# A change to a kernel

A Trainium2 kernel in Tile for eight cores. Each change is traced through the code before it is run; then its result is given, and at the end why.

## The inputs

From the reference program:

~~~python
kernel_name = 'mk_conv_preact_d1_conv_nchw384_624409'
_drawn_inputs = setup_float32
def setup_float32(seed: int = 0):
    np.random.seed(seed)
    _w = jnp.asarray
    def _rec_inputs():
        import jax
        import jax.numpy as jnp
        _gk = jax.random.key(0)
        x = -0.0001476 + 0.9999 * jax.random.normal(jax.random.fold_in(_gk, 1), (32, 384, 56, 56), jnp.float32)
        return x
    x = _rec_inputs()
    def _L0_conv_setup():
        import jax, jax.numpy as jnp
        import numpy as np
        B, C, H, W = (32, 384, 56, 56)
        key = jax.random.key(0)
        k1, k2, k3 = jax.random.split(key, 3)
        x = jax.random.normal(k1, (B, C, H, W), dtype=jnp.float32)
        weight = jax.random.normal(k2, (C, 1, H, 1), dtype=jnp.float32) * 0.02
        bias = jax.random.normal(k3, (C,), dtype=jnp.float32)
        return {'x': x, 'weight': weight, 'bias': bias}
    _L0_conv_all = _L0_conv_setup()
    _L0_conv_in = {k: v for k, v in _L0_conv_all.items() if k in ('weight', 'bias', )}
    del _L0_conv_all
    return {
        "x": x,
        "L0_conv_weight": _L0_conv_in["weight"],
        "L0_conv_bias": _L0_conv_in["bias"],
    }
def setup_float32(seed=0):
    import zlib
    import numpy as np
    out = dict(_drawn_inputs(seed))
    spreads = {}
    factors = {}
    for name, (base, spread) in spreads.items():
        noise = np.random.default_rng([zlib.crc32(name.encode()), seed]).standard_normal(out[name].shape)
        drawn = base * np.exp(spread * noise) if base else spread * noise
        out[name] = jnp.asarray(drawn.astype(out[name].dtype))
    for name, factor in factors.items():
        out[name] = (out[name] * factor).astype(out[name].dtype)
    return out
def setup_inputs():
    return {k: jnp.asarray(v).astype(jnp.bfloat16) for k, v in setup_float32(0).items()}
~~~

## The kernel

This version passes the check below.

~~~python
from concourse import mybir, bass
from concourse.libnrt import PhysicalAddress, logical_to_physical_core_id, get_dma_mask_from_physical
from concourse.masks import make_identity
NCORES = 8
B, C, H, W = 32, 384, 56, 56
F = H * W
CL = C // NCORES
GC = 12
NG = CL // GC
TPG = 3
WP = W // 2
S = 2
EPS = 1e-5
def input_shard_spec():
    ax = ("core_a", "core_b", "hbm")
    return {
        "x": (None, ax, None, None),
        "L0_conv_weight": (ax, None, None, None),
        "L0_conv_bias": (ax,),
    }
def kernel(tc, ins, outs):
    nc = tc.nc
    bf = mybir.dt.bfloat16
    f32 = mybir.dt.float32
    A = mybir.AluOpType
    AF = mybir.ActivationFunctionType
    PE, ACT, POOL, SP = (mybir.EngineType.PE, mybir.EngineType.Activation, mybir.EngineType.Pool, mybir.EngineType.SP)
    out = outs[0]
    x, wgt, bias = ins["x"], ins["L0_conv_weight"], ins["L0_conv_bias"]
    groups = [list(range(NCORES))]
    pid = nc.sync.partition_id()
    def x_rows(t, c0):
        return t[:, c0:c0 + 4].rearrange("b c h w -> c b (h w)")
    with (
        tc.sbuf_pool(name="const", bufs=1) as const,
        tc.sbuf_pool(name="xin", bufs=6) as xin,
        tc.sbuf_pool(name="work", bufs=2) as work,
        tc.sbuf_pool(name="small", bufs=4) as small,
        tc.psum_pool(name="pt", bufs=2) as ptp,
        tc.psum_pool(name="po", bufs=2) as pop,
        tc.psum_pool(name="ps", bufs=1) as psp,
        tc.tile_pool(name="dram", bufs=1, space=bass.MemoryType.DRAM) as dram,
    ):
        wd = dram.tile([CL, 2 * H], bf, name="wd")
        cblk = const.tile([2 * H, CL, 2 * H], bf, name="cblk")
        ident = const.tile([128, 128], bf, name="ident")
        sel = const.tile([128, 128], f32, name="sel")
        biasb = const.tile([128, CL // 4], bf, name="biasb")
        biasf = const.tile([128, CL // 4], f32, name="biasf")
        slots = [[const.tile([128, F], bf, name=f"slot{s}_{r}") for r in range(NCORES - 1)] for s in range(S)]
        def load_group(g):
            ts = []
            for t in range(TPG):
                xt = xin.tile([128, F], bf, name="xt")
                nc.sync.dma_start(out=xt[:], in_=x_rows(x, g * GC + 4 * t))
                ts.append(xt)
            return ts
        xts = {0: load_group(0)}
        wsrc = wgt[:, :, :, :].rearrange("c a h b -> c (a h b)")
        nc.scalar.dma_start(out=wd[:, 0:H], in_=wsrc)
        nc.scalar.dma_start(out=wd[:, H:2 * H], in_=wsrc)
        nc.gpsimd.memset(cblk[:], 0.0)
        wdap = wd[:, :]
        for w2 in range(2):
            win = bass.AP(wdap.tensor, wdap.offset + 1, [[1, H], [2 * H, CL], [1, H]])
            nc.scalar.dma_start(out=cblk[w2::2, :, w2 * H:(w2 + 1) * H], in_=win)
        for q in range(4):
            bsrc = bass.AP(bias[:].tensor, bias[:].offset + q, [[0, 32], [4, CL // 4], [1, 1]])
            nc.scalar.dma_start(out=biasb[32 * q:32 * q + 32, :].unsqueeze(2), in_=bsrc)
        nc.vector.tensor_copy(biasf[:], biasb[:])
        make_identity(nc, ident[:])
        selv = sel[:]
        nc.vector.memset(selv, 0.0)
        for d in range(-3, 4):
            nc.gpsimd.affine_select(out=selv, in_=selv, compare_op=A.not_equal, fill=1.0 / GC, base=32 * d,
                                    pattern=[[-1, 128]], channel_multiplier=1)
        for g in range(NG):
            xt3 = xts.pop(g)
            if g + 1 < NG:
                xts[g + 1] = load_group(g + 1)
            pst = psp.tile([128, 2], f32, name="pst")
            for t in range(TPG):
                bst = small.tile([128, 7, 6], f32, name="bst")
                for i in range(7):
                    nc.vector.bn_stats(out=bst[:, i, :], in_=xt3[t][:, i * 448:(i + 1) * 448])
                mv = small.tile([128, 2], f32, name="mv")
                nc.vector.bn_aggr(out=mv[:], in_=bst[:])
                nc.vector.scalar_tensor_tensor(out=mv[:, 1:2], in0=mv[:, 0:1], scalar=mv[:, 0:1], in1=mv[:, 1:2],
                                               op0=A.mult, op1=A.add)
                nc.tensor.matmul(pst[:], lhsT=sel[:], rhs=mv[:], start=(t == 0), stop=(t == TPG - 1))
            gm = small.tile([128, 2], f32, name="gm")
            nc.vector.tensor_copy(gm[:], pst[:])
            nv = small.tile([128, 1], f32, name="nv")
            nc.vector.scalar_tensor_tensor(out=nv[:], in0=gm[:, 0:1], scalar=gm[:, 0:1], in1=gm[:, 1:2],
                                           op0=A.mult, op1=A.subtract)
            va = small.tile([128, 1], f32, name="va")
            nc.vector.tensor_scalar(out=va[:], in0=nv[:], scalar1=-1.0, scalar2=0.0, op0=A.mult, op1=A.max)
            rstd = small.tile([128, 1], f32, name="rstd")
            nc.vector.tensor_scalar(out=va[:], in0=va[:], scalar1=EPS, scalar2=None, op0=A.add)
            sd = small.tile([128, 1], f32, name="sd")
            nc.scalar.activation(out=sd[:], in_=va[:], func=AF.Sqrt)
            nc.vector.reciprocal(out=rstd[:], in_=sd[:])
            for t in range(TPG):
                k = g * TPG + t
                xt = xt3[t]
                xn = work.tile([128, F], bf, name="xn")
                nc.vector.tensor_scalar(out=xn[:], in0=xt[:], scalar1=gm[:, 0:1], scalar2=rstd[:],
                                        op0=A.subtract, op1=A.mult)
                xnv = xn[:].rearrange("p (m w) -> p w m", w=WP)
                xT = work.tile([2 * H, WP, 128], bf, name="xT")
                for w0 in range(0, WP, 8):
                    nw = min(8, WP - w0)
                    pt = ptp.tile([2 * H, 8, 128], bf, name="pt")
                    for j in range(nw):
                        nc.tensor.transpose(pt[:, j, :], xnv[:, w0 + j, :], ident[:])
                    nc.scalar.copy(out=xT[:, w0:w0 + nw, :], in_=pt[:, 0:nw, :])
                ot = work.tile([128, F], bf, name="ot")
                otv = ot[:].rearrange("p (h v w) -> p h v w", v=2, w=WP)
                xv = xt[:].rearrange("p (h v w) -> p v w h", v=2, w=WP)
                for w0 in range(0, WP, 8):
                    nb = min(2, (WP - w0) // 4)
                    po = pop.tile([128, 2, 512], f32, name="po")
                    for bk in range(nb):
                        w1 = w0 + 4 * bk
                        pov = po[:, bk, 0:448].rearrange("p (v w h) -> p v w h", v=2, w=4)
                        nc.tensor.matmul(pov, lhsT=ident[:], rhs=xv[:, :, w1:w1 + 4, ::-1],
                                         start=True, stop=False, skip_group_check=True)
                        for j in range(4):
                            for q in range(4):
                                nc.tensor.matmul(pov[32 * q:32 * q + 32, :, j, :],
                                                 lhsT=xT[:, w1 + j, 32 * q:32 * q + 32],
                                                 rhs=cblk[:, 4 * k + q, :],
                                                 start=False, stop=(j == 3), skip_group_check=True,
                                                 tile_position=(0, 32 * q))
                        src = pov.rearrange("p v w h -> p h v w")[:, ::-1]
                        dst = otv[:, :, :, w1:w1 + 4]
                        if bk == 0:
                            nc.vector.tensor_scalar(out=dst, in0=src, scalar1=biasf[:, k:k + 1], scalar2=None, op0=A.add)
                        else:
                            nc.scalar.activation(out=dst, in_=src, func=AF.Identity, bias=biasf[:, k:k + 1], scale=1.0)
                sl = slots[k % S]
                with tc.collective(replica_groups=groups, shared_outs=[s[:] for s in sl], sems=1,
                                   stream=f"s{k % S}", alternate_barrier_sems=True) as cc:
                    (recv,) = cc.sems
                    for arm in tc.SwitchCoreId([POOL], n=128):
                        r = arm.logical % NCORES
                        base = arm.logical - r
                        tp = logical_to_physical_core_id(base)
                        ta = PhysicalAddress.from_phys(tp, node_id=arm.node_id_4)
                        if r:
                            cc.remote_dma(sl[r - 1][:], ot[:], remote_sem=recv, pid=ta.pnc, routing_id=ta.rid,
                                          dma_engine_mask=get_dma_mask_from_physical(arm.pa.phys, tp))
                        else:
                            cc.wait_entry_barrier(synchronizes=[])
                            n = sum(bin(get_dma_mask_from_physical(logical_to_physical_core_id(base + i), tp)).count("1")
                                    for i in range(1, NCORES))
                            cc.wait_inc(recv, n, acquire=[s[:] for s in sl])
                with tc.If(pid == 0):
                    nc.sync.dma_start(out=x_rows(out, 4 * k), in_=ot[:])
                    for r in range(1, NCORES):
                        nc.sync.dma_start(out=x_rows(out, r * CL + 4 * k), in_=sl[r - 1][:])
~~~

## The check

Each version is built for the chip and then run in the instruction-level simulator with its race detector on. The run must end, and the outputs must be finite and agree with the reference within bounds. A version can fail by a data race, a semaphore race, a deadlock, NaN or inf, wrong values, a read of memory that it has not written, or a refusal by the build. The simulator fills memory that was never written with NaN and refuses most reads of bytes that still belong to an earlier tile. Tile gives a tile its slot at its first write; tiles of one tag take their slots in the order in which the code first writes them, while other ready work may be reordered; a deadlock over slots is found when the kernel is built. The race detector takes semaphore waits and drains, with what follows from them, as order. Queue order serves between TensorE's matmuls and transposes, except in the row-tile case below; on another engine it does not order a compute instruction's write after an earlier compute instruction's read, whatever the distance. It also counts as data races, when nothing orders them, two engines on one PSUM bank and 32-partition quadrant, reads included; two matmuls from different row tiles of one tiling mode into one bank and quadrant; and two Pool instructions in which different Q7 cores both read or both write the same 16 partitions, the cores being counted from each operand's start partition. A wait on an engine's compute instruction covers its earlier compute instructions. Most reads of SBUF or PSUM bytes last written under another tensor's name are refused, padding included.

## Change 1, to the kernel above

~~~diff
--- before.py
+++ after.py
@@ -4,158 +4,257 @@
 NCORES = 8
 B, C, H, W = 32, 384, 56, 56
 F = H * W
-CL = C // NCORES
 GC = 12
-NG = CL // GC
 TPG = 3
 WP = W // 2
+FP = 128 * WP
 S = 2
 EPS = 1e-5
+CH = 392
+DVE_CH = (0, 1, 4, 5, 6)
+ACT_CH = ((2, 2), (7, 1))
+OFFS = (0, 8, 15, 22, 24)
+SENDERS = (tuple(range(1, 8)),) * 4 + ((6, 7),)
+NG = len(OFFS)
 def input_shard_spec():
-    ax = ("core_a", "core_b", "hbm")
-    return {
-        "x": (None, ax, None, None),
-        "L0_conv_weight": (ax, None, None, None),
-        "L0_conv_bias": (ax,),
-    }
+    return {}
 def kernel(tc, ins, outs):
     nc = tc.nc
     bf = mybir.dt.bfloat16
     f32 = mybir.dt.float32
     A = mybir.AluOpType
     AF = mybir.ActivationFunctionType
-    PE, ACT, POOL, SP = (mybir.EngineType.PE, mybir.EngineType.Activation, mybir.EngineType.Pool, mybir.EngineType.SP)
+    PE, ACT, DVE, POOL = (mybir.EngineType.PE, mybir.EngineType.Activation, mybir.EngineType.DVE, mybir.EngineType.Pool)
     out = outs[0]
     x, wgt, bias = ins["x"], ins["L0_conv_weight"], ins["L0_conv_bias"]
     groups = [list(range(NCORES))]
-    pid = nc.sync.partition_id()
-    def x_rows(t, c0):
-        return t[:, c0:c0 + 4].rearrange("b c h w -> c b (h w)")
+    pid = nc.sync.snap(nc.sync.partition_id(), min_val=0, max_val=NCORES - 1)
+    def rows(t, c0):
+        return t.rearrange("b c h w -> c b (h w)")
     with (
         tc.sbuf_pool(name="const", bufs=1) as const,
-        tc.sbuf_pool(name="xin", bufs=6) as xin,
+        tc.sbuf_pool(name="xin", bufs=1) as xin,
+        tc.sbuf_pool(name="otp", bufs=3) as otp,
         tc.sbuf_pool(name="work", bufs=2) as work,
         tc.sbuf_pool(name="small", bufs=4) as small,
-        tc.psum_pool(name="pt", bufs=2) as ptp,
-        tc.psum_pool(name="po", bufs=2) as pop,
+        tc.psum_pool(name="pt", bufs=3) as ptp,
+        tc.psum_pool(name="po", bufs=4) as pop,
         tc.psum_pool(name="ps", bufs=1) as psp,
         tc.tile_pool(name="dram", bufs=1, space=bass.MemoryType.DRAM) as dram,
     ):
-        wd = dram.tile([CL, 2 * H], bf, name="wd")
-        cblk = const.tile([2 * H, CL, 2 * H], bf, name="cblk")
+        wd = dram.tile([C, 2 * H], bf, name="wd")
+        cblks = [const.tile([2 * H, GC, 2 * H], bf, name=f"cblk{i}") for i in range(2)]
+        xns = [const.tile([128, FP], bf, name=f"xn{i}") for i in range(2)]
         ident = const.tile([128, 128], bf, name="ident")
         sel = const.tile([128, 128], f32, name="sel")
-        biasb = const.tile([128, CL // 4], bf, name="biasb")
-        biasf = const.tile([128, CL // 4], f32, name="biasf")
+        selb = const.tile([128, 128], f32, name="selb")
+        selq = const.tile([4, 128], bf, name="selq")
+        epst = const.tile([128, 1], f32, name="epst")
+        junk = const.tile([128, 2 * CH], bf, name="junk")
+        biasq = const.tile([4, NG * TPG], bf, name="biasq")
+        biasf = const.tile([128, NG * TPG], f32, name="biasf")
         slots = [[const.tile([128, F], bf, name=f"slot{s}_{r}") for r in range(NCORES - 1)] for s in range(S)]
-        def load_group(g):
-            ts = []
-            for t in range(TPG):
-                xt = xin.tile([128, F], bf, name="xt")
-                nc.sync.dma_start(out=xt[:], in_=x_rows(x, g * GC + 4 * t))
-                ts.append(xt)
-            return ts
-        xts = {0: load_group(0)}
+        xfix = [xin.tile([128, F], bf, name=f"xt{i}") for i in range(6)]
+        xts = {}
+        def load_tile(g, t, parts=1):
+            xt = xfix[(g * TPG + t) % 6]
+            src = x[:, bass.ds(pid * GC + (OFFS[g] * GC + 4 * t), 4)].rearrange("b c h w -> c b (h w)")
+            n = F // parts
+            for i in range(parts):
+                nc.sync.dma_start(out=xt[:, i * n:(i + 1) * n], in_=src[:, :, i * n:(i + 1) * n])
+            xts[g * TPG + t] = xt
+        def load_par(g):
+            cb = cblks[g % 2]
+            v = wd[bass.ds(pid * GC + OFFS[g] * GC, GC), 1:1 + H]
+            for w2 in range(2):
+                win = bass.AP(v.tensor, v.offset, [[1, H], [2 * H, GC], [1, H]])
+                nc.sync.dma_start(out=cb[w2::2, :, w2 * H:(w2 + 1) * H], in_=win)
+            bsrc = bias[bass.ds(pid * GC + OFFS[g] * GC, GC)].rearrange("(t q) -> q t", q=4).unsqueeze(2)
+            nc.sync.dma_start(out=biasq[:, g * TPG:(g + 1) * TPG].unsqueeze(2), in_=bsrc)
+        for t in range(TPG):
+            load_tile(0, t, parts=2)
         wsrc = wgt[:, :, :, :].rearrange("c a h b -> c (a h b)")
         nc.scalar.dma_start(out=wd[:, 0:H], in_=wsrc)
         nc.scalar.dma_start(out=wd[:, H:2 * H], in_=wsrc)
-        nc.gpsimd.memset(cblk[:], 0.0)
-        wdap = wd[:, :]
-        for w2 in range(2):
-            win = bass.AP(wdap.tensor, wdap.offset + 1, [[1, H], [2 * H, CL], [1, H]])
-            nc.scalar.dma_start(out=cblk[w2::2, :, w2 * H:(w2 + 1) * H], in_=win)
-        for q in range(4):
-            bsrc = bass.AP(bias[:].tensor, bias[:].offset + q, [[0, 32], [4, CL // 4], [1, 1]])
-            nc.scalar.dma_start(out=biasb[32 * q:32 * q + 32, :].unsqueeze(2), in_=bsrc)
-        nc.vector.tensor_copy(biasf[:], biasb[:])
+        for cb in cblks:
+            nc.vector.memset(cb[:], 0.0)
+        for xn in xns:
+            nc.vector.memset(xn[:, F:], 0.0)
+        nc.vector.memset(biasq[:], 0.0)
+        nc.vector.memset(epst[:], EPS)
+        nc.vector.memset(sel[:], 0.0)
+        nc.vector.memset(selq[:], 1.0)
         make_identity(nc, ident[:])
-        selv = sel[:]
-        nc.vector.memset(selv, 0.0)
         for d in range(-3, 4):
-            nc.gpsimd.affine_select(out=selv, in_=selv, compare_op=A.not_equal, fill=1.0 / GC, base=32 * d,
-                                    pattern=[[-1, 128]], channel_multiplier=1)
-        for g in range(NG):
-            xt3 = xts.pop(g)
-            if g + 1 < NG:
-                xts[g + 1] = load_group(g + 1)
-            pst = psp.tile([128, 2], f32, name="pst")
-            for t in range(TPG):
-                bst = small.tile([128, 7, 6], f32, name="bst")
-                for i in range(7):
-                    nc.vector.bn_stats(out=bst[:, i, :], in_=xt3[t][:, i * 448:(i + 1) * 448])
-                mv = small.tile([128, 2], f32, name="mv")
-                nc.vector.bn_aggr(out=mv[:], in_=bst[:])
-                nc.vector.scalar_tensor_tensor(out=mv[:, 1:2], in0=mv[:, 0:1], scalar=mv[:, 0:1], in1=mv[:, 1:2],
-                                               op0=A.mult, op1=A.add)
-                nc.tensor.matmul(pst[:], lhsT=sel[:], rhs=mv[:], start=(t == 0), stop=(t == TPG - 1))
+            nc.gpsimd.affine_select(out=sel[:], in_=sel[:], compare_op=A.not_equal, fill=len(DVE_CH) * CH / (F * GC),
+                                    base=32 * d, pattern=[[-1, 128]], channel_multiplier=1)
+        nc.gpsimd.affine_select(out=selq[:], in_=selq[:], compare_op=A.is_ge, fill=0.0, base=0,
+                                pattern=[[1, 128]], channel_multiplier=-32)
+        nc.gpsimd.affine_select(out=selq[:], in_=selq[:], compare_op=A.is_ge, fill=0.0, base=31,
+                                pattern=[[-1, 128]], channel_multiplier=32)
+        nc.gpsimd.tensor_scalar(out=selb[:], in0=sel[:], scalar1=1.0 / (len(DVE_CH) * CH), scalar2=None, op0=A.mult)
+        load_par(0)
+        for t in range(TPG):
+            load_tile(1, t)
+        load_par(1)
+        stats = {}
+        norm = {}
+        xTs = {}
+        def stat(g, t):
+            xt = xts[g * TPG + t]
+            bst = small.tile([128, len(DVE_CH), 6], f32, name="bst")
+            for i, c in enumerate(DVE_CH):
+                nc.vector.bn_stats(out=bst[:, i, :], in_=xt[:, c * CH:(c + 1) * CH])
+            acc = small.tile([128, 4], f32, name="acc")
+            for i, (c, n) in enumerate(ACT_CH):
+                src = xt[:, c * CH:(c + n) * CH]
+                nc.scalar.activation(out=junk[:, 0:n * CH], in_=src, func=AF.Identity, accum_out=acc[:, 2 * i:2 * i + 1])
+                nc.scalar.activation(out=junk[:, 0:n * CH], in_=src, func=AF.Square,
+                                     accum_out=acc[:, 2 * i + 1:2 * i + 2])
+            mv = small.tile([128, 2], f32, name="mv")
+            nc.vector.bn_aggr(out=mv[:], in_=bst[:])
+            nc.vector.scalar_tensor_tensor(out=mv[:, 1:2], in0=mv[:, 0:1], scalar=mv[:, 0:1], in1=mv[:, 1:2],
+                                           op0=A.mult, op1=A.add)
+            stats.setdefault(g, []).append((mv, acc))
+        def fin(g):
+            pst = psp.tile([128, 512], f32, name="pst")
+            st = stats.pop(g)
+            for t, (mv, acc) in enumerate(st):
+                nc.tensor.matmul(pst[:, 0:2], lhsT=selb[:], rhs=acc[:, 0:2], start=(t == 0), stop=False)
+                nc.tensor.matmul(pst[:, 0:2], lhsT=selb[:], rhs=acc[:, 2:4], start=False, stop=False)
+                nc.tensor.matmul(pst[:, 0:2], lhsT=sel[:], rhs=mv[:], start=False, stop=(t == TPG - 1))
             gm = small.tile([128, 2], f32, name="gm")
-            nc.vector.tensor_copy(gm[:], pst[:])
+            nc.vector.tensor_copy(gm[:], pst[:, 0:2])
             nv = small.tile([128, 1], f32, name="nv")
             nc.vector.scalar_tensor_tensor(out=nv[:], in0=gm[:, 0:1], scalar=gm[:, 0:1], in1=gm[:, 1:2],
                                            op0=A.mult, op1=A.subtract)
             va = small.tile([128, 1], f32, name="va")
             nc.vector.tensor_scalar(out=va[:], in0=nv[:], scalar1=-1.0, scalar2=0.0, op0=A.mult, op1=A.max)
+            sd = small.tile([128, 1], f32, name="sd")
+            nc.scalar.activation(out=sd[:], in_=va[:], func=AF.Sqrt, bias=epst[:])
             rstd = small.tile([128, 1], f32, name="rstd")
-            nc.vector.tensor_scalar(out=va[:], in0=va[:], scalar1=EPS, scalar2=None, op0=A.add)
-            sd = small.tile([128, 1], f32, name="sd")
-            nc.scalar.activation(out=sd[:], in_=va[:], func=AF.Sqrt)
             nc.vector.reciprocal(out=rstd[:], in_=sd[:])
-            for t in range(TPG):
-                k = g * TPG + t
-                xt = xt3[t]
-                xn = work.tile([128, F], bf, name="xn")
-                nc.vector.tensor_scalar(out=xn[:], in0=xt[:], scalar1=gm[:, 0:1], scalar2=rstd[:],
-                                        op0=A.subtract, op1=A.mult)
-                xnv = xn[:].rearrange("p (m w) -> p w m", w=WP)
-                xT = work.tile([2 * H, WP, 128], bf, name="xT")
-                for w0 in range(0, WP, 8):
-                    nw = min(8, WP - w0)
-                    pt = ptp.tile([2 * H, 8, 128], bf, name="pt")
-                    for j in range(nw):
-                        nc.tensor.transpose(pt[:, j, :], xnv[:, w0 + j, :], ident[:])
-                    nc.scalar.copy(out=xT[:, w0:w0 + nw, :], in_=pt[:, 0:nw, :])
-                ot = work.tile([128, F], bf, name="ot")
-                otv = ot[:].rearrange("p (h v w) -> p h v w", v=2, w=WP)
-                xv = xt[:].rearrange("p (h v w) -> p v w h", v=2, w=WP)
-                for w0 in range(0, WP, 8):
-                    nb = min(2, (WP - w0) // 4)
-                    po = pop.tile([128, 2, 512], f32, name="po")
-                    for bk in range(nb):
-                        w1 = w0 + 4 * bk
-                        pov = po[:, bk, 0:448].rearrange("p (v w h) -> p v w h", v=2, w=4)
-                        nc.tensor.matmul(pov, lhsT=ident[:], rhs=xv[:, :, w1:w1 + 4, ::-1],
-                                         start=True, stop=False, skip_group_check=True)
-                        for j in range(4):
-                            for q in range(4):
-                                nc.tensor.matmul(pov[32 * q:32 * q + 32, :, j, :],
-                                                 lhsT=xT[:, w1 + j, 32 * q:32 * q + 32],
-                                                 rhs=cblk[:, 4 * k + q, :],
-                                                 start=False, stop=(j == 3), skip_group_check=True,
-                                                 tile_position=(0, 32 * q))
-                        src = pov.rearrange("p v w h -> p h v w")[:, ::-1]
-                        dst = otv[:, :, :, w1:w1 + 4]
-                        if bk == 0:
-                            nc.vector.tensor_scalar(out=dst, in0=src, scalar1=biasf[:, k:k + 1], scalar2=None, op0=A.add)
-                        else:
-                            nc.scalar.activation(out=dst, in_=src, func=AF.Identity, bias=biasf[:, k:k + 1], scale=1.0)
-                sl = slots[k % S]
-                with tc.collective(replica_groups=groups, shared_outs=[s[:] for s in sl], sems=1,
-                                   stream=f"s{k % S}", alternate_barrier_sems=True) as cc:
+            norm[g] = (gm, rstd)
+        def finbias(g):
+            pb = psp.tile([128, 512], f32, name="pst")
+            nc.tensor.matmul(pb[:, 0:TPG], lhsT=selq[:], rhs=biasq[:, g * TPG:(g + 1) * TPG], start=True, stop=True)
+            nc.scalar.copy(out=biasf[:, g * TPG:(g + 1) * TPG], in_=pb[:, 0:TPG])
+        def normalize(k):
+            gm, rstd = norm[k // TPG]
+            xt, xn = xts[k], xns[k % 2]
+            parts = ((0, 8), (8, 28)) if k == 0 else ((0, 28),)
+            for a, b in parts:
+                nc.vector.tensor_scalar(out=xn[:, 0:F].rearrange("p (m w) -> p m w", w=WP)[:, :, a:b],
+                                        in0=xt[:].rearrange("p (m w) -> p m w", w=WP)[:, :, a:b],
+                                        scalar1=gm[:, 0:1], scalar2=rstd[:], op0=A.subtract, op1=A.mult)
+        def transposes(k):
+            xnv = xns[k % 2][:].rearrange("p (m w) -> p w m", w=WP)
+            xT = work.tile([2 * H, WP, 128], bf, name="xT")
+            for i, w0 in enumerate(range(0, WP, 8)):
+                nw = min(8, WP - w0)
+                pt = ptp.tile([128, 8, 128], bf, name="pt")
+                for j in range(nw):
+                    nc.tensor.transpose(pt[:, j, :], xnv[:, w0 + j, :], ident[:])
+                if k == 0 and i % 2 == 1:
+                    nc.vector.tensor_copy(out=xT[:, w0:w0 + nw, :], in_=pt[0:2 * H, 0:nw, :])
+                else:
+                    nc.scalar.copy(out=xT[:, w0:w0 + nw, :], in_=pt[0:2 * H, 0:nw, :])
+            xTs[k] = xT
+        def conv(k):
+            g, t = divmod(k, TPG)
+            xt, xT, cb = xts.pop(k), xTs.pop(k), cblks[g % 2]
+            ot = otp.tile([128, F], bf, name="ot")
+            otv = ot[:].rearrange("p (h v w) -> p h v w", v=2, w=WP)
+            xv = xt[:].rearrange("p (h v w) -> p v w h", v=2, w=WP)
+            xh = xt[:].rearrange("p (h v w) -> p h v w", v=2, w=WP)
+            bcol = biasf[:, k:k + 1]
+            for i, w1 in enumerate(range(0, WP, 4)):
+                on_act = i in (2, 5)
+                po = pop.tile([128, 512], f32, name="po")
+                pov = po[:, 0:448].rearrange("p (v w h) -> p v w h", v=2, w=4)
+                if on_act:
+                    nc.tensor.matmul(pov, lhsT=ident[:], rhs=xv[:, :, w1:w1 + 4, ::-1],
+                                     start=True, stop=False, skip_group_check=True)
+                for j in range(4):
+                    for q in range(4):
+                        nc.tensor.matmul(pov[32 * q:32 * q + 32, :, j, :],
+                                         lhsT=xT[:, w1 + j, 32 * q:32 * q + 32],
+                                         rhs=cb[:, 4 * t + q, :],
+                                         start=not on_act, stop=True, skip_group_check=True,
+                                         tile_position=(0, 32 * q))
+                src = pov.rearrange("p v w h -> p h v w")[:, ::-1]
+                dst = otv[:, :, :, w1:w1 + 4]
+                if on_act:
+                    nc.scalar.activation(out=dst, in_=src, func=AF.Identity, bias=bcol, scale=1.0)
+                else:
+                    nc.vector.scalar_tensor_tensor(out=dst, in0=src, scalar=bcol, in1=xh[:, :, :, w1:w1 + 4],
+                                                   op0=A.add, op1=A.add)
+            return ot
+        def send(k, ot):
+            g, t = divmod(k, TPG)
+            sl = slots[k % S]
+            snd = SENDERS[g]
+            if g * TPG + t < 6:
+                with tc.If(pid == 0):
+                    nc.sync.dma_start(out=out[:, OFFS[g] * GC + 4 * t:OFFS[g] * GC + 4 * t + 4]
+                                      .rearrange("b c h w -> c b (h w)"), in_=ot[:])
+            np_ = 4 if k == 0 else 2
+            n = 128 // np_
+            for p in range(np_):
+                pr = slice(p * n, (p + 1) * n)
+                dsts = [sl[r - 1][pr] for r in snd]
+                with tc.collective(replica_groups=groups, shared_outs=dsts, sems=1,
+                                   stream=f"q{p}" if k == 0 else f"s{k % S}_{p}", alternate_barrier_sems=True) as cc:
                     (recv,) = cc.sems
                     for arm in tc.SwitchCoreId([POOL], n=128):
                         r = arm.logical % NCORES
                         base = arm.logical - r
                         tp = logical_to_physical_core_id(base)
                         ta = PhysicalAddress.from_phys(tp, node_id=arm.node_id_4)
-                        if r:
-                            cc.remote_dma(sl[r - 1][:], ot[:], remote_sem=recv, pid=ta.pnc, routing_id=ta.rid,
+                        if r in snd:
+                            cc.remote_dma(sl[r - 1][pr], ot[pr], remote_sem=recv, pid=ta.pnc, routing_id=ta.rid,
                                           dma_engine_mask=get_dma_mask_from_physical(arm.pa.phys, tp))
+                        elif r == 0:
+                            cc.wait_entry_barrier(synchronizes=[])
+                            tot = sum(bin(get_dma_mask_from_physical(logical_to_physical_core_id(base + i), tp)).count("1")
+                                      for i in snd)
+                            cc.wait_inc(recv, tot, acquire=dsts)
                         else:
                             cc.wait_entry_barrier(synchronizes=[])
-                            n = sum(bin(get_dma_mask_from_physical(logical_to_physical_core_id(base + i), tp)).count("1")
-                                    for i in range(1, NCORES))
-                            cc.wait_inc(recv, n, acquire=[s[:] for s in sl])
                 with tc.If(pid == 0):
-                    nc.sync.dma_start(out=x_rows(out, 4 * k), in_=ot[:])
-                    for r in range(1, NCORES):
-                        nc.sync.dma_start(out=x_rows(out, r * CL + 4 * k), in_=sl[r - 1][:])
+                    for r in snd:
+                        c0 = (r + OFFS[g]) * GC + 4 * t + p * n // 32
+                        nc.sync.dma_start(out=out[:, c0:c0 + n // 32].rearrange("b c h w -> c b (h w)"), in_=sl[r - 1][pr])
+        NK = NG * TPG
+        with tc.manual_schedule(engines={PE, ACT, DVE}):
+            for t in range(TPG):
+                stat(0, t)
+            fin(0)
+            finbias(0)
+            normalize(0)
+            transposes(0)
+            normalize(1)
+            for k in range(NK):
+                g, t = divmod(k, TPG)
+                if k > 0 and k + 1 < NK:
+                    transposes(k + 1)
+                ot = conv(k)
+                if k == 0:
+                    transposes(1)
+                send(k, ot)
+                if g + 1 < NG:
+                    if t == 0:
+                        stat(g + 1, 0)
+                    elif t == 1:
+                        stat(g + 1, 1)
+                        stat(g + 1, 2)
+                        fin(g + 1)
+                        finbias(g + 1)
+                if k + 2 < NK:
+                    normalize(k + 2)
+                if g + 2 < NG:
+                    cond = (pid > 0) if g + 2 < 4 else (pid > 5)
+                    with tc.If(cond):
+                        load_tile(g + 2, t)
+                        if t == 2:
+                            load_par(g + 2)
~~~

### Trace

**Step 1, inventory by hunk.**
- Constants: `CL` goes. `FP`=3584, `CH`=392, `DVE_CH`, `ACT_CH`, `OFFS`, `SENDERS` are new; `NG`=5.
- `input_shard_spec` returns `{}`; `pid` is snapped within 0..7.
- Pools: fixed `xfix` (6), `otp` 3, `pt` 3, `po` 4 at one bank each, `ps` 1. New tiles in `const` are `cblks`, `xns`, `selb`, `selq`, `epst`, `junk` and `biasq`.
- Loads use `bass.ds(pid * GC + ...)`; later ones sit under `tc.If`.
- Statistics are split between DVE and ACT; bias is spread by a matmul.
- Transposes are 128 wide; the residual add moves to DVE for five of seven banks.
- Sends are split into quarters (k=0) or halves, with new streams and a sender subset.
- A manual order covers PE, ACT and DVE.

**Step 2, coverage of channels.** There are 384/12 = 32 groups. Core r takes group `OFFS[g]+r`: 0–7, 8–15, 15–22, 22–29, 24–31. Core 0 stores its own tiles for k<6, which is groups 0 and 8. Senders 1–7 give 1–7, 9–15, 16–22 and 23–29, and `(6, 7)` gives 30 and 31. All 32 are written exactly once. The largest row end is 84+288+12 = 384, inside the tensor. The last window element is 1+55+55 = 111 of 112.

**Step 3, skipped loads.** Do cores outside the condition read unwritten bytes? Core 0 at k=6 reads `xfix[0]`, still tile 0 under the same fixed tile. Its `cblks[0]` holds group 0's weights, and biasq column 6 holds zero from `nc.vector.memset(biasq[:], 0.0)`. The results are finite and unsent. Cores 1–5 at g=4 are alike.

**Step 4, space.** Slots 14×6272 = 87808, xfix 37632, ot 18816, xT 14336, xns 14336, cblks 5376, the rest about 4 KB: roughly 182 KB. The Trainium skill's SBUF page puts the usable part near 208 KiB. PSUM is 3+4+1 = 8 banks, provided `pst` and `pb` share a tag. Both carry `name="pst"`, and the passing slots already depend on the name, since they come from one expression with bufs=1. That fits exactly.

**Step 5, statistics.** Chunks 0,1,4,5,6 plus 2–3 and 7 make 8×392 = 3136. `sel` weighs a DVE mean by 1960/(3136·12). `selb` is that over 1960, hence 1/(3136·12) for raw sums. `acc` columns are sum, square, sum, square, and both pairs are added. The only `start` is at t=0 of the first matmul and `stop` closes the last, so no other group's start clears the bits midway. All four `acc` columns are written by `accum_out` before the matmul reads them. EPS now comes through `bias=epst[:]`, memset earlier.

**Step 6, bias.** `selq` keeps 0 ≤ f−32p ≤ 31, so row q is one on 32q..32q+31. The matmul gives partition p the value `biasq[p//32, t]`, matching channel 4t+q. The gm copy drains `pst` before `pb` takes the slot: PE waits on DVE, whose copy precedes in the manual order. No cycle forms.

**Step 7, transposes.** Is the pad defined? `xn[:, F:]` is memset to zero, and `normalize` writes only 0:F. View m=0..127 therefore reads 3136 data and 448 pad columns. Output is [128,128] bf16, eight per bank, with unit step, so pairs are whole words. Only rows 0:112 are copied out.

**Step 8, conv banks.** Banks 2 and 5 keep the identity matmul with start, then accumulate. In the other five, every one of 16 matmuls has start=True. Could a later start spoil an earlier result? By the Trainium skill's PSUM page `first_mm` clears bits, not data; each (q, j) column set is written once and never accumulated on. The data stays. The DVE add has one PSUM operand and one SBUF operand, each [56,2,4] per partition, three free dims. The source h is reversed and `xh` is not; the old `::-1` on x was undone by the same reversal, so rows agree.

**Step 9, manual order.** k=0: transposes(0), normalize(1), conv(0), transposes(1), stat(1,0), normalize(2). k=1: transposes(2), conv(1), stat(1,1), stat(1,2), fin(1), normalize(3). So norm[1] exists before its use. Middle, k=7: fin(3) precedes normalize(9). k=14: no transposes, only conv. xT(k+1) needs xT(k−1), freed by conv(k−1). normalize(k+2) reuses xns[k%2] after transposes(k) has been issued and Tile's wait applies. `load_tile(g+2,t)` fills xfix[k%6] after conv(k); `load_par` refills cblks[g%2] after the group's last conv. mv and acc hold three live of four.

**Step 10, sends.** k=0 uses streams q0..q3 on quarters; k=2 uses s0_0 and s0_1 on halves of the same slots. Could a k=2 sender overwrite unread data? `shared_outs=dsts` ties the entry barrier to those bytes, whose readers are core 0's store DMAs of k=0; a change of stream does not drop that tie. For reuse on s0, k=10 to k=12: core 0's readiness needs slots 5 and 6 read, and those reads follow `cc.wait_inc(recv, tot, acquire=dsts)` of k=10. So late increments of k=10 are spent. `tot` counts only `snd`, and in g=4 only cores 6 and 7 send. Cores 1–5 still execute `wait_entry_barrier`, so each barrier round is consumed on every core. Pool's order is the same program on all cores, so no crossed waiting appears.

**Step 11, output addresses.** k=0, p=3, n=32: c0=(r+0)·12+3, one channel. Otherwise p=1 gives +2, two channels. `sl[r-1][pr]` matches 32 or 64 partitions. Core 0's own store covers four channels; no overlap.

**Step 12, dynamic window.** `bass.AP(v.tensor, v.offset, ...)` needs `v.offset` to carry the pid term. If it carried only the static part, all cores would use group OFFS[g]'s weights. The printed lines do not settle that representation; the Trainium skill does not say. The slice is taken with `bass.ds` precisely before `.offset` is read, and no printed line shows a loss.

**Step 13, weighing.** No fault follows from the lines. The riskiest new accesses are the pid-dependent weight window and the slot reuse across streams; the latter is closed by `shared_outs=dsts` with `acquire=dsts`. The former leaves some risk of wrong values. The forecast is that this version passes.

Verdict before the run: it passes the check (chance of passing: 73 in 100).

### Result

The version passed the check.

## Why change 1 passed

A near version read memory that it had not written, or went out of bounds:

~~~text
concourse.bass_interp.WorkerFailure: Worker process crashed during simulation: 1 (exit code 1)
Worker 1 raised RuntimeError: Attempt to read data for sbuf tensor xt_1126 (id: 58) accessed memory that's potentially conflicting with
- xt_149 (line 59, id: 32)
~~~

From that version to this one:

~~~diff
--- before.py
+++ after.py
@@ -34,5 +34,5 @@
     with (
         tc.sbuf_pool(name="const", bufs=1) as const,
-        tc.sbuf_pool(name="xin", bufs=6) as xin,
+        tc.sbuf_pool(name="xin", bufs=1) as xin,
         tc.sbuf_pool(name="otp", bufs=3) as otp,
         tc.sbuf_pool(name="work", bufs=2) as work,
@@ -55,7 +55,8 @@
         biasf = const.tile([128, NG * TPG], f32, name="biasf")
         slots = [[const.tile([128, F], bf, name=f"slot{s}_{r}") for r in range(NCORES - 1)] for s in range(S)]
+        xfix = [xin.tile([128, F], bf, name=f"xt{i}") for i in range(6)]
         xts = {}
         def load_tile(g, t, parts=1):
-            xt = xin.tile([128, F], bf, name="xt")
+            xt = xfix[(g * TPG + t) % 6]
             src = x[:, bass.ds(pid * GC + (OFFS[g] * GC + 4 * t), 4)].rearrange("b c h w -> c b (h w)")
             n = F // parts
@@ -80,4 +81,5 @@
         for xn in xns:
             nc.vector.memset(xn[:, F:], 0.0)
+        nc.vector.memset(biasq[:], 0.0)
         nc.vector.memset(epst[:], EPS)
         nc.vector.memset(sel[:], 0.0)
~~~

The likeliest break was the skipped load. From group 2 on, loads stand under `cond = (pid > 0) if g + 2 < 4 else (pid > 5)`, yet every core runs `stat`, `normalize` and `conv` for all 15 tiles. Core 0 therefore reads tiles 6 to 11 without loading them, and cores 0 to 5 tiles 12 to 14.

Two lines keep those reads defined. `xt = xfix[(g * TPG + t) % 6]` reuses six permanent tiles, so core 0's tile 6 is `xfix[0]`, last written under the same name by tile 0's load. `nc.vector.memset(biasq[:], 0.0)` gives the bias columns of a skipped `load_par` a value; `cblks` are fixed tiles with older weights. The results on skipping cores are finite and never sent, since `SENDERS` leaves those cores out.

The near version took `xin.tile([128, F], bf, name="xt")` per load. A core that skipped the DMA then read a new tile whose slot still held an older tile's bytes: `xt_1126` against `xt_149`, likely tile 6 over tile 0, whose load only core 0 skips; the message names worker 1 and does not say which core that is. The deciding rule, stated by the check and shown by the message, is that most reads of SBUF or PSUM bytes last written under another tensor's name are refused. Without the bias memset alone: not run.

On a chip. No chip run of this version is shown, and a pass in the simulator leaves that open.

The trace in hindsight. Step 3 decided it: it named `xfix[0]`, `cblks[0]` and biasq column 6 for core 0 at k=6, and the same case for cores 1–5 at g=4, which is what the near version's message turns on. Recounted: 3136 samples, 8 PSUM banks, groups 0 to 31 each written once.

Step 12 left open whether `v.offset` carries the pid term; the agreeing outputs settle that the windows follow the core. Step 10 leaned on the collective's ordering between streams, whose code is not printed; the simulator found no race there. Step 13 ranked the weight window and the slots above the skipped loads, where the near version had failed.

To carry over. When a change puts a tile's load under a per-core condition while all cores still compute on it, check for each skipping core that the bytes read were last written under that same tile's name, small parameter tiles included.
